# A change to a kernel

A Trainium2 kernel in Tile. Each change is traced through the code before it is run; then its result is given, and at the end why.

## The reference

~~~python
import numpy as np
import jax
import jax.numpy as jnp
def _softmax(x, axis=-1):
    return jax.nn.softmax(x, axis=axis)
def _gelu(x):
    return jax.nn.gelu(x, approximate=True)
def _silu(x):
    return jax.nn.silu(x)
def _sigmoid(x):
    return jax.nn.sigmoid(x)
def _layernorm(x, axis=-1, eps=1e-5):
    m = jnp.mean(x, axis=axis, keepdims=True)
    v = jnp.var(x, axis=axis, keepdims=True)
    return (x - m) / jnp.sqrt(v + eps)
def _scatter_add(tgt, idx, src, axis=0):
    return tgt.at[idx].add(src)
def _segment_sum(src, seg, n):
    return jax.ops.segment_sum(src, seg, n)
kernel_name = 'mk_conv_preact_d2_conv_nchw48_bc757a'
def setup_inputs(seed: int = 0):
    np.random.seed(seed)
    _w = jnp.asarray
    def _rec_inputs():
        import jax
        import jax.numpy as jnp
        _gk = jax.random.key(seed)
        x = -0.0004039 + 1 * jax.random.normal(jax.random.fold_in(_gk, 1), (32, 48, 64, 128), jnp.float32)
        return x
    x = _rec_inputs()
    def _L0_conv_setup():
        import jax, jax.numpy as jnp
        import numpy as np
        B, C, H, W = (32, 48, 64, 128)
        K = 5
        def _conv1d(x, w, b):
            y = jax.lax.conv_general_dilated(x, w, window_strides=(1,), padding=[(2, 2)], dimension_numbers=('NCH', 'OIH', 'NCH'))
            return y + b[None, :, None]
        key = jax.random.key(seed)
        ks = jax.random.split(key, 7)
        s = 0.02
        return {'x': jax.random.normal(ks[0], (B, C, H, W), dtype=jnp.float32), 'down_w': jax.random.normal(ks[1], (C, C, K), dtype=jnp.float32) * s, 'down_b': jax.random.normal(ks[2], (C,), dtype=jnp.float32) * s, 'right_w': jax.random.normal(ks[3], (C, C, K), dtype=jnp.float32) * s, 'right_b': jax.random.normal(ks[4], (C,), dtype=jnp.float32) * s, 'left_w': jax.random.normal(ks[5], (C, C, K), dtype=jnp.float32) * s, 'left_b': jax.random.normal(ks[6], (C,), dtype=jnp.float32) * s}
    _L0_conv_all = _L0_conv_setup()
    _L0_conv_in = {k: v for k, v in _L0_conv_all.items() if k in ('down_w', 'down_b', 'right_w', 'right_b', 'left_w', 'left_b', )}
    del _L0_conv_all
    def _L1_conv_setup():
        import jax, jax.numpy as jnp
        import numpy as np
        B, C, H, W = (32, 48, 64, 128)
        K = 5
        def _conv1d(x, w, b):
            y = jax.lax.conv_general_dilated(x, w, window_strides=(1,), padding=[(2, 2)], dimension_numbers=('NCH', 'OIH', 'NCH'))
            return y + b[None, :, None]
        key = jax.random.key(seed)
        ks = jax.random.split(key, 7)
        s = 0.02
        return {'x': jax.random.normal(ks[0], (B, C, H, W), dtype=jnp.float32), 'down_w': jax.random.normal(ks[1], (C, C, K), dtype=jnp.float32) * s, 'down_b': jax.random.normal(ks[2], (C,), dtype=jnp.float32) * s, 'right_w': jax.random.normal(ks[3], (C, C, K), dtype=jnp.float32) * s, 'right_b': jax.random.normal(ks[4], (C,), dtype=jnp.float32) * s, 'left_w': jax.random.normal(ks[5], (C, C, K), dtype=jnp.float32) * s, 'left_b': jax.random.normal(ks[6], (C,), dtype=jnp.float32) * s}
    _L1_conv_all = _L1_conv_setup()
    _L1_conv_in = {k: v for k, v in _L1_conv_all.items() if k in ('down_w', 'down_b', 'right_w', 'right_b', 'left_w', 'left_b', )}
    del _L1_conv_all
    return {
        "x": x,
        "L0_conv_down_w": _L0_conv_in["down_w"],
        "L0_conv_down_b": _L0_conv_in["down_b"],
        "L0_conv_right_w": _L0_conv_in["right_w"],
        "L0_conv_right_b": _L0_conv_in["right_b"],
        "L0_conv_left_w": _L0_conv_in["left_w"],
        "L0_conv_left_b": _L0_conv_in["left_b"],
        "L1_conv_down_w": _L1_conv_in["down_w"],
        "L1_conv_down_b": _L1_conv_in["down_b"],
        "L1_conv_right_w": _L1_conv_in["right_w"],
        "L1_conv_right_b": _L1_conv_in["right_b"],
        "L1_conv_left_w": _L1_conv_in["left_w"],
        "L1_conv_left_b": _L1_conv_in["left_b"],
    }
def reference(x, L0_conv_down_w, L0_conv_down_b, L0_conv_right_w, L0_conv_right_b, L0_conv_left_w, L0_conv_left_b, L1_conv_down_w, L1_conv_down_b, L1_conv_right_w, L1_conv_right_b, L1_conv_left_w, L1_conv_left_b):
    import jax
    import jax.numpy as jnp
    def _L0_conv_ref(x, down_w, down_b, right_w, right_b, left_w, left_b):
        import jax, jax.numpy as jnp
        import numpy as np
        B, C, H, W = (32, 48, 64, 128)
        K = 5
        def _conv1d(x, w, b):
            y = jax.lax.conv_general_dilated(x, w, window_strides=(1,), padding=[(2, 2)], dimension_numbers=('NCH', 'OIH', 'NCH'))
            return y + b[None, :, None]
        Bb, Cc, Hh, Ww = x.shape
        def step(w, b):
            def f(carry, inp):
                nxt = inp + _conv1d(carry, w, b)
                return (nxt, nxt)
            return f
        xs = jnp.moveaxis(x, 2, 0)
        d0 = xs[0]
        _, d_rest = jax.lax.scan(step(down_w, down_b), d0, xs[1:])
        D = jnp.concatenate([d0[None], d_rest], 0)
        seq = jnp.concatenate([D[Hh - 3::-1], D[Hh - 1:Hh]], 0)
        u0 = D[Hh - 1]
        _, u_rest = jax.lax.scan(step(down_w, down_b), u0, seq)
        U = jnp.concatenate([u0[None], u_rest], 0)[::-1]
        ws = jnp.moveaxis(jnp.moveaxis(U, 0, 2), 3, 0)
        r0 = ws[0]
        _, r_rest = jax.lax.scan(step(right_w, right_b), r0, ws[1:])
        R = jnp.concatenate([r0[None], r_rest], 0)
        l0 = R[Ww - 1]
        _, l_rest = jax.lax.scan(step(left_w, left_b), l0, R[Ww - 2::-1])
        L = jnp.concatenate([l0[None], l_rest], 0)[::-1]
        return jnp.moveaxis(L, 0, 3)
    def _L1_conv_ref(x, down_w, down_b, right_w, right_b, left_w, left_b):
        import jax, jax.numpy as jnp
        import numpy as np
        B, C, H, W = (32, 48, 64, 128)
        K = 5
        def _conv1d(x, w, b):
            y = jax.lax.conv_general_dilated(x, w, window_strides=(1,), padding=[(2, 2)], dimension_numbers=('NCH', 'OIH', 'NCH'))
            return y + b[None, :, None]
        Bb, Cc, Hh, Ww = x.shape
        def step(w, b):
            def f(carry, inp):
                nxt = inp + _conv1d(carry, w, b)
                return (nxt, nxt)
            return f
        xs = jnp.moveaxis(x, 2, 0)
        d0 = xs[0]
        _, d_rest = jax.lax.scan(step(down_w, down_b), d0, xs[1:])
        D = jnp.concatenate([d0[None], d_rest], 0)
        seq = jnp.concatenate([D[Hh - 3::-1], D[Hh - 1:Hh]], 0)
        u0 = D[Hh - 1]
        _, u_rest = jax.lax.scan(step(down_w, down_b), u0, seq)
        U = jnp.concatenate([u0[None], u_rest], 0)[::-1]
        ws = jnp.moveaxis(jnp.moveaxis(U, 0, 2), 3, 0)
        r0 = ws[0]
        _, r_rest = jax.lax.scan(step(right_w, right_b), r0, ws[1:])
        R = jnp.concatenate([r0[None], r_rest], 0)
        l0 = R[Ww - 1]
        _, l_rest = jax.lax.scan(step(left_w, left_b), l0, R[Ww - 2::-1])
        L = jnp.concatenate([l0[None], l_rest], 0)[::-1]
        return jnp.moveaxis(L, 0, 3)
    def _gn(v, G=16, eps=1e-5):
        B_, C_, H_, W_ = v.shape
        g = v.reshape(B_, G, C_ // G, H_, W_)
        m = jnp.mean(g, axis=(2, 3, 4), keepdims=True)
        s = jnp.var(g, axis=(2, 3, 4), keepdims=True)
        return ((g - m) / jnp.sqrt(s + eps)).reshape(v.shape)
    def _ln_c(v, eps=1e-6):
        m = jnp.mean(v, axis=1, keepdims=True)
        s = jnp.var(v, axis=1, keepdims=True)
        return (v - m) / jnp.sqrt(s + eps)
    def _ln_t(v, eps=1e-5):
        m = jnp.mean(v, axis=-1, keepdims=True)
        s = jnp.var(v, axis=-1, keepdims=True)
        return (v - m) / jnp.sqrt(s + eps)
    def _to_tokens(v):
        B_, C_, H_, W_ = v.shape
        return v.reshape(B_, C_, H_ * W_).transpose(0, 2, 1)
    def _from_tokens(t, like):
        B_, C_, H_, W_ = like.shape
        return t.transpose(0, 2, 1).reshape(B_, C_, H_, W_)
    x = x + _L0_conv_ref(_gn(x), L0_conv_down_w, L0_conv_down_b, L0_conv_right_w, L0_conv_right_b, L0_conv_left_w, L0_conv_left_b)
    x = x + _L1_conv_ref(_gn(x), L1_conv_down_w, L1_conv_down_b, L1_conv_right_w, L1_conv_right_b, L1_conv_left_w, L1_conv_left_b)
    return x
~~~

## The kernel

This version passes the check below.

~~~python
from contextlib import ExitStack
import concourse.bass as bass
import concourse.tile as tile
from concourse import mybir
from concourse._compat import with_exitstack
F32 = mybir.dt.float32
AF = mybir.ActivationFunctionType
ALU = mybir.AluOpType
C = 48
ODD = 64
P = ODD + C
TAPS = 5
GROUPS = 16
GN_EPS = 1e-5
SIDES = (slice(0, C), slice(ODD, ODD + C))
GB = 8
HB = GB // 2
E8 = 8
FULL = 128
NG = E8 * C // FULL
SHIFT = 20
CH = 2
RB = 8
DOWN, RIGHT, LEFT = range(3)
LOADS = tuple(slice(a, b) for a, b in ((0, 4), (4, 12), (12, 20))) + tuple(
    slice(a, min(a + 8, 64)) for a in range(20, 64, 8)
)
EARLY = 3
PRODUCTS = (
    (0, 0, 0),
    (0, 1, 0),
    (1, 0, 0),
    (1, 1, 0),
    (2, 0, -1),
    (2, 1, 0),
    (1, 2, 0),
    (0, 2, 1),
    (2, 2, 0),
)
def pieces():
    for e in range(E8):
        lo = C * e
        while lo < C * (e + 1):
            hi = min(C * (e + 1), (lo // FULL + 1) * FULL)
            yield e, lo - C * e, hi - C * e, lo // FULL, lo % FULL
            lo = hi
PIECES = tuple(pieces())
@with_exitstack
def kernel_body(
    ctx: ExitStack,
    tc: tile.TileContext,
    x: bass.AP,
    w: bass.AP,
    bias: bass.AP,
    mask: bass.AP,
    out: bass.AP,
):
    nc = tc.nc
    B, _, H, W = x.shape
    HP = H // 2
    NK = W // E8
    N = NK * GB
    ROW = NG * N
    PAIR = W * GB
    NGRP = B // GB
    NCH = HP // CH
    cpool = ctx.enter_context(tc.tile_pool(name="cpool", bufs=1))
    stat_pool = ctx.enter_context(tc.tile_pool(name="stat", bufs=2))
    dram = ctx.enter_context(tc.tile_pool(name="dram", bufs=1, space=bass.MemoryType.DRAM))
    ps_row = ctx.enter_context(
        tc.tile_pool(name="ps_row", bufs=1, space=bass.MemoryType.PSUM)
    )
    ps_col = ctx.enter_context(
        tc.tile_pool(name="ps_col", bufs=2, space=bass.MemoryType.PSUM)
    )
    ps_stat = ctx.enter_context(
        tc.tile_pool(name="ps_stat", bufs=1, space=bass.MemoryType.PSUM)
    )
    def const(shape, name):
        return cpool.tile(shape, F32, tag=name, name=name)
    arena = const([FULL, SHIFT * ROW + HP * PAIR], "arena")
    wd = const([FULL, len(PRODUCTS), FULL], "wd")
    wc = const([P, 2, 3, P], "wc")
    bd = const([FULL, 2, NG], "bd")
    bc = const([P, 2, 3], "bc")
    mask_sb = const([P, P], "mask_sb")
    maskp = const([P, NG, FULL], "maskp")
    last = const([FULL, ROW], "last")
    nats = [const([P, CH, PAIR], f"nat{i}") for i in range(2)]
    perms = [const([P, CH, PAIR], f"perm{i}") for i in range(2)]
    stages = [
        [dram.tile([H, C, PAIR], F32, tag=f"{k}{g}", name=f"{k}{g}") for g in range(NGRP)]
        for k in ("xin", "mid")
    ]
    rows = arena[:, 0 : H * ROW].rearrange("p (h o n) -> p h o n", h=H, o=NG)
    cols = arena[0:P, SHIFT * ROW :].rearrange(
        "p (q e k b) -> p q e k b", q=HP, e=E8, k=NK
    )
    nc.gpsimd.memset(arena[32:64], 0.0)
    for t in nats + perms:
        nc.vector.memset(t[32:64], 0.0)
    nc.vector.memset(wd, 0.0)
    nc.scalar.dma_start(mask_sb, mask)
    nc.scalar.dma_start(bc, bias)
    for e, c0, c1, o, p0 in PIECES:
        nc.scalar.dma_start(bd[p0 : p0 + c1 - c0, :, o], bias[c0:c1, :, DOWN])
        nc.scalar.dma_start(maskp[:, o, p0 : p0 + c1 - c0], mask[:, c0:c1])
    def load_row_weights(layer: int, eng):
        for eo, a0, a1, o, m0 in PIECES:
            for k in range(TAPS):
                shift, ei = divmod(eo + k - TAPS // 2, E8)
                d, si = divmod(k, 2)
                for e, c0, c1, i, p0 in PIECES:
                    if e == ei:
                        eng.dma_start(
                            wd[
                                p0 : p0 + c1 - c0,
                                PRODUCTS.index((i, o, shift)),
                                m0 : m0 + a1 - a0,
                            ],
                            w[SIDES[si], layer, DOWN, d, SIDES[0]][c0:c1, a0:a1],
                        )
    def load_col_weights(layer: int, eng):
        eng.dma_start(wc, w[:, layer, RIGHT : LEFT + 1])
    def stat_tile(n, name, key):
        return stat_pool.tile([P, n], F32, tag=name, name=f"{name}_{key}")
    def collect(st, j: int, t, key: str):
        for b in range(GB):
            nc.vector.bn_stats(st[:, b, j, :], t[:, b])
    def scaling(st, key: str):
        mv = stat_tile(2 * GB, "mv", key).rearrange("p (b k) -> p b k", k=2)
        for b in range(GB):
            nc.vector.bn_aggr(mv[:, b], st[:, b].rearrange("p j k -> p (j k)"))
        ps = ps_stat.tile([FULL, NG + 1, 2 * GB], F32, tag="ps_stat", name=f"ps_{key}")
        nc.tensor.matmul(ps[0:P, NG, 0:GB], mask_sb, mv[:, :, 0], start=True, stop=True)
        pair = stat_tile(2 * GB, "pair", key)
        nc.vector.tensor_copy(pair[:, 0:GB], mv[:, :, 0])
        dev = stat_tile(GB, "dev", key)
        nc.vector.tensor_tensor(dev, mv[:, :, 0], ps[0:P, NG, 0:GB], ALU.subtract)
        sq = stat_tile(GB, "sq", key)
        nc.vector.tensor_tensor(sq, dev, dev, ALU.mult)
        nc.vector.tensor_tensor(pair[:, GB:], sq, mv[:, :, 1], ALU.add)
        for o in range(NG):
            nc.tensor.matmul(ps[:, o], maskp[:, o], pair, start=True, stop=True)
        def small(name, bufs=None):
            t = stat_pool.tile(
                [FULL, NG * GB], F32, tag=name, name=f"{name}_{key}", bufs=bufs
            )
            return t.rearrange("p (o b) -> p o b", o=NG)
        var = small("var")
        nc.vector.tensor_scalar(var, ps[:, 0:NG, GB:], GN_EPS, None, ALU.add)
        mean = small("mean")
        nc.vector.tensor_copy(mean, ps[:, 0:NG, 0:GB])
        std = small("std")
        nc.scalar.activation(std, var, AF.Sqrt)
        r0 = small("r0")
        nc.vector.reciprocal(r0, std)
        t0 = small("t0")
        nc.vector.tensor_tensor(t0, var, r0, ALU.mult)
        t1 = small("t1")
        nc.vector.tensor_tensor(t1, t0, r0, ALU.mult)
        t2 = small("t2")
        nc.vector.tensor_scalar(t2, t1, -0.5, 1.5, ALU.mult, ALU.add)
        scale = small("scale", 2 * NGRP)
        nc.vector.tensor_tensor(scale, r0, t2, ALU.mult)
        offset = small("offset", 2 * NGRP)
        nc.vector.scalar_tensor_tensor(offset, mean, -1.0, scale, ALU.mult, ALU.mult)
        return scale, offset
    def prepare(g: int):
        st = stat_pool.tile([P, GB, NCH, 6], F32, tag="st", name=f"st_x{g}", bufs=1)
        for j in range(NCH):
            nat, perm = nats[j % 2], perms[j % 2]
            h0 = 2 * CH * j
            nat = nat.rearrange("p r n -> p (r n)").rearrange("p (b n) -> p b n", b=GB)
            for s in range(2):
                h = h0 + s * CH
                nc.sync.dma_start(
                    nat[SIDES[s]],
                    x[g * GB : (g + 1) * GB, :, h : h + CH].rearrange(
                        "b c h w -> c b (h w)"
                    ),
                )
            collect(st, j, nat, f"x{g}_{j}")
            nat = nat.rearrange("p b (r k e) -> p r e k b", r=CH, e=E8)
            perm5 = perm.rearrange("p r (e k b) -> p r e k b", e=E8, k=NK)
            for r in range(CH):
                nc.gpsimd.tensor_copy(perm5[:, r], nat[:, r])
            for s in range(2):
                h = h0 + s * CH
                nc.sync.dma_start(
                    stages[0][g][h : h + CH].rearrange("h c n -> c h n"), perm[SIDES[s]]
                )
            yield
        return scaling(st, f"x{g}")
    def fetch(layer: int, g: int, j: int, scale, offset):
        hs = LOADS[j]
        src = stages[layer][g][hs].rearrange("h c (e n) -> e c h n", e=E8)
        for e, c0, c1, o, p0 in PIECES:
            nc.sync.dma_start(rows[p0 : p0 + c1 - c0, hs, o], src[e][c0:c1])
        view = rows[:, hs].rearrange("p h o (k b) -> p o b h k", b=GB)
        for o in range(NG):
            for b in range(GB):
                nc.scalar.activation(
                    view[:, o, b],
                    view[:, o, b],
                    AF.Identity,
                    bias=offset[:, o, b : b + 1],
                    scale=scale[:, o, b : b + 1],
                )
    def hand_over(j: int):
        qs = slice(RB // 2 * j, RB // 2 * (j + 1))
        for r in range(2):
            src = rows[:, RB * j : RB * (j + 1)].rearrange("p (q r) o n -> r o p q n", r=2)
            dst = cols[SIDES[r], qs].rearrange("p q e k b -> e p q (k b)")
            for e, c0, c1, o, p0 in PIECES:
                nc.sync.dma_start(dst[e][c0:c1], src[r, o][p0 : p0 + c1 - c0])
    def residual(layer: int, g: int, q: int, i: int, st):
        nat, perm = nats[i % 2], perms[i % 2]
        src = stages[layer][g].rearrange("(q r) c n -> r c q n", r=2)
        for r in range(2):
            nc.sync.dma_start(nat[SIDES[r]], src[r, :, q : q + CH])
        res = cols[:, q : q + CH].rearrange("p q e k b -> p q (e k b)")
        if layer == 0:
            nc.gpsimd.tensor_tensor(res, res, nat, ALU.add)
            dst = stages[1][g].rearrange("(q r) c n -> r c q n", r=2)
            for r in range(2):
                nc.sync.dma_start(dst[r, :, q : q + CH], res[SIDES[r]])
            collect(
                st,
                i,
                cols[:, q : q + CH].rearrange("p q e k b -> p b (q e k)"),
                f"m{g}_{i}",
            )
        else:
            for t in range(CH):
                nc.gpsimd.tensor_tensor(
                    perm[:, t].rearrange("p (b k e) -> p b k e", b=GB, k=NK),
                    cols[:, q + t].rearrange("p e k b -> p b k e"),
                    nat[:, t].rearrange("p (e k b) -> p b k e", e=E8, k=NK),
                    ALU.add,
                )
                for r in range(2):
                    nc.sync.dma_start(
                        out[g * GB : (g + 1) * GB, :, 2 * (q + t) + r].rearrange(
                            "b c w -> c b w"
                        ),
                        perm[SIDES[r], t].rearrange("p (b w) -> p b w", b=GB),
                    )
    def row_step(layer: int, key: str, prev, inp, dst):
        ps = [
            ps_row.tile([FULL, N], F32, tag=f"row{o}", name=f"row{o}_{key}")
            for o in range(NG)
        ]
        left = [sum(1 for p in PRODUCTS if p[1] == o) for o in range(NG)]
        seen = [0] * NG
        for n, (i, o, s) in enumerate(PRODUCTS):
            seen[o] += 1
            a, b = max(0, -s) * GB, N - max(0, s) * GB
            nc.tensor.matmul(
                ps[o][:, a:b],
                wd[:, n],
                prev[:, i, a + s * GB : b + s * GB],
                start=seen[o] == 1,
                stop=seen[o] == left[o],
            )
            if seen[o] == left[o]:
                nc.vector.scalar_tensor_tensor(
                    dst[:, o], ps[o], bd[:, layer, o : o + 1], inp[:, o], ALU.add, ALU.add
                )
    def col_step(layer: int, way: int, half: int, key: str, v0: int, v1: int):
        def col(v):
            k, e = divmod(v, E8)
            return cols[:, :, e, k, half * HB : (half + 1) * HB]
        prev, dst = col(v0), col(v1)
        ps = ps_col.tile([P, HP, HB], F32, tag=f"col{half}", name=f"col_{key}")
        wt = wc[:, way - RIGHT]
        nc.tensor.matmul(ps, wt[:, 1], prev, start=True, stop=False)
        nc.tensor.matmul(
            ps[:, 1:HP], wt[:, 0], prev[:, 0 : HP - 1], start=False, stop=False
        )
        nc.tensor.matmul(
            ps[:, 0 : HP - 1], wt[:, 2], prev[:, 1:HP], start=False, stop=True
        )
        nc.vector.scalar_tensor_tensor(
            dst, ps, bc[:, layer, way : way + 1], dst, ALU.add, ALU.add
        )
    passes = [(layer, g) for layer in range(2) for g in range(NGRP)]
    coeffs = {}
    mid_stats = {}
    def drive(gen, key):
        coeffs[key] = yield from gen
    def drain(n: int):
        layer, g = passes[n]
        st = None
        if layer == 0:
            st = stat_pool.tile([P, GB, NCH, 6], F32, tag="st", name=f"st_m{g}", bufs=1)
        first = (H - SHIFT) * ROW // (CH * PAIR) + 1
        order = list(range(first)) + list(range(NCH - 1, first - 1, -1))
        loads = list(range(EARLY, len(LOADS))) if n + 1 < len(passes) else []
        for i, j in enumerate(order):
            residual(layer, g, CH * j, i, st)
            free = SHIFT + (i + 1) * CH * PAIR // ROW
            while loads and (i >= first or LOADS[loads[0]].stop <= free):
                fetch(*passes[n + 1], loads.pop(0), *coeffs[passes[n + 1]])
            yield
        if layer == 0:
            coeffs[1, g] = scaling(st, f"m{g}")
    def scans(n: int):
        layer, g = passes[n]
        key = f"{layer}{g}"
        for h in range(1, H):
            row_step(layer, f"{key}d{h}", rows[:, h - 1], rows[:, h], rows[:, h])
            yield "down", h
        nc.gpsimd.tensor_copy(last, rows[:, H - 1].rearrange("p o n -> p (o n)"))
        end = last.rearrange("p (o n) -> p o n", o=NG)
        for h in range(H - 2, -1, -1):
            row_step(
                layer, f"{key}u{h}", rows[:, h + 1], rows[:, h - 1] if h else end, rows[:, h]
            )
            if h % RB == 0:
                hand_over(h // RB)
            yield "up", h
        for v in range(1, W):
            for half in range(2):
                col_step(layer, RIGHT, half, f"{key}r{v}{half}", v - 1, v)
            yield "right", v
        for v in range(W - 2, -1, -1):
            for half in range(2):
                col_step(layer, LEFT, half, f"{key}l{v}{half}", v + 1, v)
            yield "left", v
    load_row_weights(0, nc.scalar)
    load_col_weights(0, nc.scalar)
    for _ in drive(prepare(0), (0, 0)):
        pass
    for j in range(len(LOADS)):
        fetch(0, 0, j, *coeffs[0, 0])
    for n, (layer, g) in enumerate(passes):
        nxt = passes[n + 1] if n + 1 < len(passes) else None
        left_over = drain(n - 1) if n else None
        ahead = None
        if nxt and nxt[0] == 0:
            ahead = drive(prepare(nxt[1]), nxt)
        for stage, i in scans(n):
            if stage in ("down", "up") and left_over:
                t = i if stage == "down" else 2 * H - 2 - i
                due = t % 2 == 0 if t <= 18 else t % 6 == 0
                if due and next(left_over, "end") == "end":
                    left_over = None
            if stage == "right":
                if ahead and i % 7 == 0 and next(ahead, "end") == "end":
                    ahead = None
                if i == 1 and nxt and nxt[0] != layer:
                    load_row_weights(nxt[0], nc.sync)
            if stage == "left" and nxt and i % 32 == 31 and i < 96:
                fetch(*nxt, 2 - i // 32, *coeffs[nxt])
        if nxt and nxt[0] != layer:
            load_col_weights(nxt[0], nc.sync)
    for _ in drain(len(passes) - 1):
        pass
_WAYS = ("down", "right", "left")
def _weights(np, inputs):
    w = np.zeros((P, 2, 3, 3, P), np.float32)
    b = np.zeros((P, 2, 3), np.float32)
    for layer in range(2):
        for way, name in enumerate(_WAYS):
            taps = np.asarray(inputs[f"L{layer}_conv_{name}_w"]).transpose(2, 1, 0)
            bias = np.asarray(inputs[f"L{layer}_conv_{name}_b"])
            for so in range(2):
                b[SIDES[so], layer, way] = bias
                for si in range(2):
                    for d in range(3):
                        k = 2 * (d - 1) + si - so + TAPS // 2
                        if 0 <= k < TAPS:
                            w[SIDES[si], layer, way, d, SIDES[so]] = taps[k]
    return w, b
def _group_mask(np):
    group = np.full(P, -1)
    for s in SIDES:
        group[s] = np.arange(C) // (C // GROUPS)
    same = (group[:, None] == group[None, :]) & (group[:, None] >= 0)
    return np.where(same, np.float32(GROUPS / (2 * C)), np.float32(0))
def kernel(**inputs):
    import numpy as np
    import concourse.bacc as bacc
    from concourse.bass_utils import run_bass_kernel_spmd
    x = np.ascontiguousarray(inputs["x"])
    w, b = _weights(np, inputs)
    arrays = {"in_x": x, "in_w": w, "in_b": b, "in_mask": _group_mask(np)}
    nc = bacc.Bacc("TRN2", target_bir_lowering=False, num_devices=1)
    args = [
        nc.dram_tensor(name, a.shape, mybir.dt.from_np(a.dtype), kind="ExternalInput").ap()
        for name, a in arrays.items()
    ]
    args.append(nc.dram_tensor("out_0", x.shape, F32, kind="ExternalOutput").ap())
    with tile.TileContext(nc) as tc:
        kernel_body(tc, *args)
    r = run_bass_kernel_spmd(nc, [arrays], core_ids=[0])
    return r.results[0]["out_0"]
~~~

## The check

Each version is built for the chip and then run in the instruction-level simulator with its race detector on. The run must end, and the outputs must be finite and agree with the reference within bounds. A version can fail by a data race, a semaphore race, a deadlock, NaN or inf, wrong values, a read of memory that it has not written, or a refusal by the build. The simulator fills memory that was never written with NaN and refuses most reads of bytes that still belong to an earlier tile. Tile gives a tile its slot at its first write; tiles of one tag take their slots in the order in which the code first writes them, while other ready work may be reordered; a deadlock over slots is found when the kernel is built. The race detector takes semaphore waits and drains, with what follows from them, as order. Queue order serves between TensorE's matmuls and transposes, except in the row-tile case below; on another engine it does not order a compute instruction's write after an earlier compute instruction's read, whatever the distance. It also counts as data races, when nothing orders them, two engines on one PSUM bank and 32-partition quadrant, reads included; two matmuls from different row tiles of one tiling mode into one bank and quadrant; and two Pool instructions in which different Q7 cores both read or both write the same 16 partitions, the cores being counted from each operand's start partition. A wait on an engine's compute instruction covers its earlier compute instructions. Most reads of SBUF or PSUM bytes last written under another tensor's name are refused, padding included.

## Change 1, to the kernel above

~~~diff
--- before.py
+++ after.py
@@ -26,6 +26,7 @@
     slice(a, min(a + 8, 64)) for a in range(20, 64, 8)
 )
 EARLY = 3
+SPLITS = {4: 8, 2: 4, 0: 2}
 PRODUCTS = (
     (0, 0, 0),
     (0, 1, 0),
@@ -96,7 +97,7 @@
     cols = arena[0:P, SHIFT * ROW :].rearrange(
         "p (q e k b) -> p q e k b", q=HP, e=E8, k=NK
     )
-    nc.gpsimd.memset(arena[32:64], 0.0)
+    nc.gpsimd.memset(arena[32:64, H * ROW + 7 * CH * PAIR :], 0.0)
     for t in nats + perms:
         nc.vector.memset(t[32:64], 0.0)
     nc.vector.memset(wd, 0.0)
@@ -123,23 +124,61 @@
     def load_col_weights(layer: int, eng):
         eng.dma_start(wc, w[:, layer, RIGHT : LEFT + 1])
     def stat_tile(n, name, key):
-        return stat_pool.tile([P, n], F32, tag=name, name=f"{name}_{key}")
-    def collect(st, j: int, t, key: str):
-        for b in range(GB):
-            nc.vector.bn_stats(st[:, b, j, :], t[:, b])
-    def scaling(st, key: str):
-        mv = stat_tile(2 * GB, "mv", key).rearrange("p (b k) -> p b k", k=2)
-        for b in range(GB):
-            nc.vector.bn_aggr(mv[:, b], st[:, b].rearrange("p j k -> p (j k)"))
+        bufs = 1 if n > 2 * GB else None
+        return stat_pool.tile([P, n], F32, tag=name, name=f"{name}_{key}", bufs=bufs)
+    class Moments:
+        def __init__(self, parts: int, n: int, key: str):
+            self.T, self.n, self.key = parts, n, key
+            mean = stat_tile(GB * parts, f"mean{parts}", key)
+            dev2 = stat_tile(GB * parts, f"dev2{parts}", key)
+            self.mean = mean.rearrange("p (b t) -> p b t", t=parts)
+            self.dev2 = dev2.rearrange("p (b t) -> p b t", t=parts)
+    def collect(mo, t: int, views, key: str):
+        bs = slice(min(views), max(views) + 1)
+        for b, view in views.items():
+            nc.scalar.activation(
+                view, view, AF.Identity, accum_out=mo.mean[:, b, t : t + 1]
+            )
+        neg = stat_tile(GB, "neg", key)
+        nc.gpsimd.tensor_scalar(neg[:, bs], mo.mean[:, bs, t], -1.0 / mo.n, None, ALU.mult)
+        nc.gpsimd.tensor_scalar(
+            mo.mean[:, bs, t], mo.mean[:, bs, t], 1.0 / mo.n, None, ALU.mult
+        )
+        for b, view in views.items():
+            nc.scalar.activation(
+                view,
+                view,
+                AF.Square,
+                bias=neg[:, b : b + 1],
+                accum_out=mo.dev2[:, b, t : t + 1],
+            )
+    def scaling(mo):
+        key, T = mo.key, mo.T
         ps = ps_stat.tile([FULL, NG + 1, 2 * GB], F32, tag="ps_stat", name=f"ps_{key}")
-        nc.tensor.matmul(ps[0:P, NG, 0:GB], mask_sb, mv[:, :, 0], start=True, stop=True)
         pair = stat_tile(2 * GB, "pair", key)
-        nc.vector.tensor_copy(pair[:, 0:GB], mv[:, :, 0])
-        dev = stat_tile(GB, "dev", key)
-        nc.vector.tensor_tensor(dev, mv[:, :, 0], ps[0:P, NG, 0:GB], ALU.subtract)
-        sq = stat_tile(GB, "sq", key)
+        if T > 1:
+            total = stat_tile(GB, "total", key)
+            nc.vector.tensor_reduce(total, mo.mean, mybir.AxisListType.X, ALU.add)
+            nc.vector.tensor_scalar(pair[:, 0:GB], total, 1.0 / T, None, ALU.mult)
+        else:
+            nc.vector.tensor_copy(pair[:, 0:GB], mo.mean[:, :, 0])
+        nc.tensor.matmul(ps[0:P, NG, 0:GB], mask_sb, pair[:, 0:GB], start=True, stop=True)
+        mean_p = stat_tile(GB, "mean_p", key)
+        nc.vector.tensor_copy(mean_p, ps[0:P, NG, 0:GB])
+        dev = stat_tile(GB * T, f"dev{T}", key).rearrange("p (b t) -> p b t", t=T)
+        nc.vector.tensor_tensor(
+            dev, mo.mean, mean_p.unsqueeze(2).to_broadcast([P, GB, T]), ALU.subtract
+        )
+        sq = stat_tile(GB * T, f"sq{T}", key).rearrange("p (b t) -> p b t", t=T)
         nc.vector.tensor_tensor(sq, dev, dev, ALU.mult)
-        nc.vector.tensor_tensor(pair[:, GB:], sq, mv[:, :, 1], ALU.add)
+        all_sq = stat_tile(GB * T, f"all{T}", key).rearrange("p (b t) -> p b t", t=T)
+        nc.vector.scalar_tensor_tensor(all_sq, mo.dev2, 1.0 / mo.n, sq, ALU.mult, ALU.add)
+        if T > 1:
+            total2 = stat_tile(GB, "total2", key)
+            nc.vector.tensor_reduce(total2, all_sq, mybir.AxisListType.X, ALU.add)
+            nc.vector.tensor_scalar(pair[:, GB:], total2, 1.0 / T, None, ALU.mult)
+        else:
+            nc.vector.tensor_copy(pair[:, GB:], all_sq[:, :, 0])
         for o in range(NG):
             nc.tensor.matmul(ps[:, o], maskp[:, o], pair, start=True, stop=True)
         def small(name, bufs=None):
@@ -166,10 +205,44 @@
         offset = small("offset", 2 * NGRP)
         nc.vector.scalar_tensor_tensor(offset, mean, -1.0, scale, ALU.mult, ALU.mult)
         return scale, offset
+    def input_moments(g: int):
+        parts, n = 2, H * W // 4
+        mo = Moments(parts, n, f"x{g}")
+        coeffs[0, g] = mo
+        for b in range(GB):
+            for t in range(parts):
+                tile_ = perms[t].rearrange("p r n -> p (r n)")
+                flat = x[g * GB + b].rearrange("c (s t h) w -> s t c (h w)", s=2, t=parts)
+                for s in range(2):
+                    nc.sync.dma_start(tile_[SIDES[s]], flat[s, t])
+                collect(mo, t, {b: tile_}, f"x{g}_{b}{t}")
+                yield
+        coeffs[0, g] = scaling(mo)
+    def result_moments(g: int):
+        mo = Moments(NCH, W * CH, f"m{g}")
+        src = stages[1][g].rearrange("(q r) c n -> r c q n", r=2)
+        for j in range(NCH):
+            t = perms[j % 2]
+            for r in range(2):
+                nc.sync.dma_start(t[SIDES[r]], src[r, :, CH * j : CH * (j + 1)])
+            view = t.rearrange("p q (n b) -> p b (q n)", b=GB)
+            collect(mo, j, {b: view[:, b] for b in range(GB)}, f"m{g}_{j}")
+            yield
+        coeffs[1, g] = scaling(mo)
     def prepare(g: int):
-        st = stat_pool.tile([P, GB, NCH, 6], F32, tag="st", name=f"st_x{g}", bufs=1)
+        first = g == 0
+        if first:
+            at = H * ROW + 7 * CH * PAIR
+            st = arena[0:P, at : at + GB * NCH * 6].rearrange(
+                "p (b j k) -> p b j k", b=GB, j=NCH
+            )
         for j in range(NCH):
             nat, perm = nats[j % 2], perms[j % 2]
+            if first and j >= 2:
+                at = H * ROW + CH * PAIR * (j - 2 if j < 9 else j - 16)
+                nat = arena[0:P, at : at + CH * PAIR].rearrange("p (r n) -> p r n", r=CH)
+                eng = nc.vector if j % 2 else nc.gpsimd
+                eng.memset(nat[32:64], 0.0)
             h0 = 2 * CH * j
             nat = nat.rearrange("p r n -> p (r n)").rearrange("p (b n) -> p b n", b=GB)
             for s in range(2):
@@ -180,7 +253,9 @@
                         "b c h w -> c b (h w)"
                     ),
                 )
-            collect(st, j, nat, f"x{g}_{j}")
+            if first:
+                for b in range(GB):
+                    nc.vector.bn_stats(st[:, b, j, :], nat[:, b])
             nat = nat.rearrange("p b (r k e) -> p r e k b", r=CH, e=E8)
             perm5 = perm.rearrange("p r (e k b) -> p r e k b", e=E8, k=NK)
             for r in range(CH):
@@ -191,12 +266,19 @@
                     stages[0][g][h : h + CH].rearrange("h c n -> c h n"), perm[SIDES[s]]
                 )
             yield
-        return scaling(st, f"x{g}")
+        if first:
+            mo = Moments(1, 1, "x0")
+            mv = stat_tile(2 * GB, "mv", "x0").rearrange("p (b k) -> p b k", k=2)
+            for b in range(GB):
+                nc.vector.bn_aggr(mv[:, b], st[:, b].rearrange("p j k -> p (j k)"))
+            nc.vector.tensor_copy(mo.mean[:, :, 0], mv[:, :, 0])
+            nc.vector.tensor_copy(mo.dev2[:, :, 0], mv[:, :, 1])
+            coeffs[0, 0] = scaling(mo)
     def fetch(layer: int, g: int, j: int, scale, offset):
         hs = LOADS[j]
         src = stages[layer][g][hs].rearrange("h c (e n) -> e c h n", e=E8)
         for e, c0, c1, o, p0 in PIECES:
-            nc.sync.dma_start(rows[p0 : p0 + c1 - c0, hs, o], src[e][c0:c1])
+            nc.scalar.dma_start(rows[p0 : p0 + c1 - c0, hs, o], src[e][c0:c1])
         view = rows[:, hs].rearrange("p h o (k b) -> p o b h k", b=GB)
         for o in range(NG):
             for b in range(GB):
@@ -207,30 +289,25 @@
                     bias=offset[:, o, b : b + 1],
                     scale=scale[:, o, b : b + 1],
                 )
-    def hand_over(j: int):
-        qs = slice(RB // 2 * j, RB // 2 * (j + 1))
+    def hand_over(h0: int, h1: int):
+        qs = slice(h0 // 2, h1 // 2)
         for r in range(2):
-            src = rows[:, RB * j : RB * (j + 1)].rearrange("p (q r) o n -> r o p q n", r=2)
+            eng = nc.scalar if r and h1 <= RB else nc.sync
+            src = rows[:, h0:h1].rearrange("p (q r) o n -> r o p q n", r=2)
             dst = cols[SIDES[r], qs].rearrange("p q e k b -> e p q (k b)")
             for e, c0, c1, o, p0 in PIECES:
-                nc.sync.dma_start(dst[e][c0:c1], src[r, o][p0 : p0 + c1 - c0])
-    def residual(layer: int, g: int, q: int, i: int, st):
+                eng.dma_start(dst[e][c0:c1], src[r, o][p0 : p0 + c1 - c0])
+    def residual(layer: int, g: int, q: int, i: int):
         nat, perm = nats[i % 2], perms[i % 2]
         src = stages[layer][g].rearrange("(q r) c n -> r c q n", r=2)
         for r in range(2):
             nc.sync.dma_start(nat[SIDES[r]], src[r, :, q : q + CH])
-        res = cols[:, q : q + CH].rearrange("p q e k b -> p q (e k b)")
         if layer == 0:
-            nc.gpsimd.tensor_tensor(res, res, nat, ALU.add)
+            res = cols[:, q : q + CH].rearrange("p q e k b -> p q (e k b)")
+            nc.gpsimd.tensor_tensor(nat, res, nat, ALU.add)
             dst = stages[1][g].rearrange("(q r) c n -> r c q n", r=2)
             for r in range(2):
-                nc.sync.dma_start(dst[r, :, q : q + CH], res[SIDES[r]])
-            collect(
-                st,
-                i,
-                cols[:, q : q + CH].rearrange("p q e k b -> p b (q e k)"),
-                f"m{g}_{i}",
-            )
+                nc.sync.dma_start(dst[r, :, q : q + CH], nat[SIDES[r]])
         else:
             for t in range(CH):
                 nc.gpsimd.tensor_tensor(
@@ -246,6 +323,44 @@
                         ),
                         perm[SIDES[r], t].rearrange("p (b w) -> p b w", b=GB),
                     )
+    def last_residual(g: int, part: int):
+        kn = NK // 4
+        ks = slice(part * kn, (part + 1) * kn)
+        nq = 4 * CH
+        for i, q in enumerate(range(0, HP, nq)):
+            nat, perm = nats[i % 2], perms[i % 2]
+            nat = nat.rearrange("p r n -> p (r n)").rearrange(
+                "p (q e n) -> p q e n", q=nq, e=E8
+            )
+            perm = perm.rearrange("p r n -> p (r n)").rearrange("p (q n) -> p q n", q=nq)
+            for t in range(nq):
+                for r in range(2):
+                    nc.sync.dma_start(
+                        nat[SIDES[r], t],
+                        stages[1][g][2 * (q + t) + r].rearrange(
+                            "c (e k b) -> c e k b", e=E8, k=NK
+                        )[:, :, ks],
+                    )
+            for t in range(nq):
+                eng = nc.vector if part == 0 and t % 3 else nc.gpsimd
+                eng.tensor_tensor(
+                    perm[:, t].rearrange("p (b k e) -> p b k e", b=GB, k=kn),
+                    cols[:, q + t, :, ks].rearrange("p e k b -> p b k e"),
+                    nat[:, t].rearrange("p e (k b) -> p b k e", k=kn),
+                    ALU.add,
+                )
+                for r in range(2):
+                    dma = nc.scalar if part == 0 and r else nc.sync
+                    dma.dma_start(
+                        out[
+                            g * GB : (g + 1) * GB,
+                            :,
+                            2 * (q + t) + r,
+                            part * kn * E8 : (part + 1) * kn * E8,
+                        ].rearrange("b c w -> c b w"),
+                        perm[SIDES[r], t].rearrange("p (b w) -> p b w", b=GB),
+                    )
+            yield
     def row_step(layer: int, key: str, prev, inp, dst):
         ps = [
             ps_row.tile([FULL, N], F32, tag=f"row{o}", name=f"row{o}_{key}")
@@ -286,25 +401,18 @@
         )
     passes = [(layer, g) for layer in range(2) for g in range(NGRP)]
     coeffs = {}
-    mid_stats = {}
-    def drive(gen, key):
-        coeffs[key] = yield from gen
     def drain(n: int):
         layer, g = passes[n]
-        st = None
-        if layer == 0:
-            st = stat_pool.tile([P, GB, NCH, 6], F32, tag="st", name=f"st_m{g}", bufs=1)
+        nxt = passes[n + 1]
         first = (H - SHIFT) * ROW // (CH * PAIR) + 1
         order = list(range(first)) + list(range(NCH - 1, first - 1, -1))
-        loads = list(range(EARLY, len(LOADS))) if n + 1 < len(passes) else []
+        loads = list(range(EARLY, len(LOADS)))
         for i, j in enumerate(order):
-            residual(layer, g, CH * j, i, st)
+            residual(layer, g, CH * j, i)
             free = SHIFT + (i + 1) * CH * PAIR // ROW
             while loads and (i >= first or LOADS[loads[0]].stop <= free):
-                fetch(*passes[n + 1], loads.pop(0), *coeffs[passes[n + 1]])
+                fetch(*nxt, loads.pop(0), *coeffs[nxt])
             yield
-        if layer == 0:
-            coeffs[1, g] = scaling(st, f"m{g}")
     def scans(n: int):
         layer, g = passes[n]
         key = f"{layer}{g}"
@@ -317,8 +425,10 @@
             row_step(
                 layer, f"{key}u{h}", rows[:, h + 1], rows[:, h - 1] if h else end, rows[:, h]
             )
-            if h % RB == 0:
-                hand_over(h // RB)
+            if h % RB == 0 and h:
+                hand_over(h, h + RB)
+            elif h in SPLITS:
+                hand_over(h, SPLITS[h])
             yield "up", h
         for v in range(1, W):
             for half in range(2):
@@ -330,33 +440,63 @@
             yield "left", v
     load_row_weights(0, nc.scalar)
     load_col_weights(0, nc.scalar)
-    for _ in drive(prepare(0), (0, 0)):
+    for _ in prepare(0):
         pass
     for j in range(len(LOADS)):
         fetch(0, 0, j, *coeffs[0, 0])
+    def advance(gens, name):
+        if name in gens and next(gens[name], "end") == "end":
+            del gens[name]
+    side = {}
     for n, (layer, g) in enumerate(passes):
         nxt = passes[n + 1] if n + 1 < len(passes) else None
-        left_over = drain(n - 1) if n else None
-        ahead = None
+        if n:
+            side["drain"] = drain(n - 1)
         if nxt and nxt[0] == 0:
-            ahead = drive(prepare(nxt[1]), nxt)
+            side["moments"] = input_moments(nxt[1])
+        elif n == NGRP - 1:
+            side["moments"] = result_moments(0)
         for stage, i in scans(n):
-            if stage in ("down", "up") and left_over:
+            if stage in ("down", "up"):
                 t = i if stage == "down" else 2 * H - 2 - i
-                due = t % 2 == 0 if t <= 18 else t % 6 == 0
-                if due and next(left_over, "end") == "end":
-                    left_over = None
+                if (t % 3 == 0) if t <= 27 else t % 6 == 0:
+                    advance(side, "drain")
+                if t % 7 == 1:
+                    advance(side, "moments")
             if stage == "right":
-                if ahead and i % 7 == 0 and next(ahead, "end") == "end":
-                    ahead = None
-                if i == 1 and nxt and nxt[0] != layer:
-                    load_row_weights(nxt[0], nc.sync)
-            if stage == "left" and nxt and i % 32 == 31 and i < 96:
-                fetch(*nxt, 2 - i // 32, *coeffs[nxt])
+                if i == 1:
+                    while "drain" in side:
+                        advance(side, "drain")
+                    while "moments" in side:
+                        advance(side, "moments")
+                    if nxt and nxt[0] == 0:
+                        side["prepare"] = prepare(nxt[1])
+                    if NGRP - 1 <= n < 2 * NGRP - 2:
+                        side["moments"] = result_moments(n + 2 - NGRP)
+                    if nxt and nxt[0] != layer:
+                        load_row_weights(nxt[0], nc.sync)
+                if i % 7 == 0:
+                    advance(side, "prepare")
+                if i % 15 == 0:
+                    advance(side, "moments")
+            if stage == "left":
+                if i == W - 2:
+                    while "prepare" in side:
+                        advance(side, "prepare")
+                if nxt and i % 32 == 31 and i < 96:
+                    fetch(*nxt, 2 - i // 32, *coeffs[nxt])
+                if i % 15 == 0:
+                    advance(side, "moments")
+                if not nxt and i % 32 == 0:
+                    side["last"] = last_residual(g, i // 32)
+                if not nxt and i % 8 == 0:
+                    advance(side, "last")
+        while "moments" in side:
+            advance(side, "moments")
+        while "last" in side:
+            advance(side, "last")
         if nxt and nxt[0] != layer:
             load_col_weights(nxt[0], nc.sync)
-    for _ in drain(len(passes) - 1):
-        pass
 _WAYS = ("down", "right", "left")
 def _weights(np, inputs):
     w = np.zeros((P, 2, 3, 3, P), np.float32)
~~~

### Trace

1. The diff, in order.
- `SPLITS` is new. The arena gap memset shrinks to columns `H*ROW+7*CH*PAIR` onward.
- `stat_tile` takes one buffer when n > 16. `Moments`, `collect` and `scaling` are rewritten: ScalarE sums into `mean{parts}` and `dev2{parts}`, plus new tags `neg`, `total`, `mean_p`, `dev{T}`, `sq{T}`, `all{T}`, `total2`.
- `input_moments` and `result_moments` are new generators over `perms`.
- `prepare(0)` uses arena windows as `nat`, and `st` moves into the arena.
- `fetch` DMAs go to the scalar queue. `hand_over` takes row bounds.
- `residual` in layer 0 now writes its sum into `nat` instead of `res`.
- `last_residual` is new. `drain`, `scans` and the driver are rescheduled through `side`.

2. Sizes: ROW=384, PAIR=1024, N=128, NG=3, NCH=16, NGRP=4. The arena has 7680+32768=40448 floats, or 161792 B. The other constants are wd 4608, wc 2688, bd and bc 32+32 padded, mask 448, maskp 1536, last 1536, nats 16384, perms 16384. The sum is 205440 B.
Stat tags:
- parts 1: 128. parts 2: 256. parts 16 (one buffer): 1024.
- neg 64, pair 128, total 64, total2 64, mean_p 64, mv 128.
- dev/sq/all: T=1 192, T=2 384, T=16 1536.
- small: 7·96·2=1344, and scale/offset 1536.

That is 6912 B. The total is 212352 B against about 212,800 B, so it fits with about 450 B left. The tags `dev2` (T=2) and `dev22` (Moments) do not collide.

3. Does the reduced memset leave gap partitions 48..63 of the arena unwritten? Cols spans 7680..40448. Rows (128 partitions) write 0..24576. Windows j=2..8 lie at 24576+2048·(0..6), ending at 38912, and each gets `eng.memset(nat[32:64], 0.0)`. The explicit memset covers 38912..40448. `st` takes 38912..39680 of it and leaves finite statistics there. Windows j=9..15 start at 10240 and end at 24576. Every byte is written under the name arena, so this closes.

4. `hand_over` splits: h=4 gives rows 4..8, h=2 gives 2..4, h=0 gives 0..2. Multiples of 8 above 0 give whole blocks. Rows 4..8 land at 9728..11776, which is old rows 25..30, already handed over. Block 32..40 lands at 24064..28160, touching rows 62 and 63, also handed over. This closes.

5. Coefficient timing. `input_moments(1..3)` runs in passes 0..2 and is exhausted by right i=1. `result_moments(0)` runs in pass 3; `stages[1][0]` was written by drain(0) in pass 1. `result_moments(1)` (pass 3, right) reads what drain(1) wrote in pass 2, and 2 and 3 follow in passes 4 and 5. Each is exhausted by the end of its pass, before `fetch(*nxt, ...)` of the following one. `last_residual` parts 3, 2, 1, 0 start at i=96, 64, 32, 0, when columns 32·part upward are final. There are four chunks each, and four advances each for parts 3, 2 and 1; part 0 gets one advance at i=0 and is finished by the `while "last" in side` loop. This closes.

6. Which partitions do the moment passes touch? `input_moments` DMAs only `tile_[SIDES[s]]`, partitions 0..47 and 64..111. `collect` runs `nc.scalar.activation(view, view, AF.Identity, ...)` and then `AF.Square` with `bias=neg` in place over all 112. The gap 48..63 is never refreshed by the DMA, so each collect replaces v there by (v−mean)². Is the gap zero every time?

7. Pass 0: `prepare(0)` copies `perm5[:, r] <- nat[:, r]` over all P from nats with a zeroed gap, so the perm gap is 0. `input_moments(1)` keeps 0: sum 0, neg 0, square 0. `prepare(1)` also copies 0, because no drain has run. In pass 1, `input_moments(2)` still sees 0.

8. Pass 1 runs drain(0). `nc.gpsimd.tensor_tensor(nat, res, nat, ALU.add)` covers all 112 partitions. Is the gap of `res` zero? Cols shares columns 7680..24576 with rows, whose PIECES fill all 128 partitions with real data. `hand_over` writes only SIDES, and the earlier zeros there are overwritten by `fetch` and `row_step`. `col_step` adds zero weights' product and a zero bias in the gap, leaving the old row values. So chunks 0..8 (first=9) have gap values of normalised scan data, magnitude about 1: each scan step has gain about 0.02·√240 ≈ 0.31, so the values stay near unit variance.

9. The nat DMA refreshes only SIDES, so the gap of nat accumulates. nat0 receives chunks 0, 2, 4, 6, 8 and nat1 receives 1, 3, 5, 7. The spread is about 2.2 to 2.4. Chunks 15..9 add mostly zero there, besides the finite `st` leftovers.

10. Pass 1, right: `prepare(2)` does not re-zero the nat gap, since `eng.memset` needs `first and j >= 2`. Its copy writes nat0's gap into perms[0] and nat1's into perms[1]. The perm gap is now nonzero on entry to pass 2.

11. Pass 2: nxt=(0,3), so `input_moments(3)` collects on perms[0] eight times (b=0..7, t=0), with n=64·128/4=2048, the tile's own length. The largest gap deviation over 16·2048 elements is about 10.
- b=0: about 1e2, mean about 6.
- b=1: about 9e3.
- b=2: about 8e7.
- b=3: about 6e15.
- b=4: about 4e31.
- b=5: about 1e63, beyond fp32, so inf.
- b=6: sum inf, neg −inf, and inf−inf gives NaN.

A starting value somewhat smaller delays this by one trip, and two remain. perms[1] behaves alike.

12. Do the zero mask rows protect the result? `scaling` runs `nc.tensor.matmul(ps[0:P, NG, 0:GB], mask_sb, pair[:, 0:GB], ...)`, which contracts over all 112 partitions, gap included. Zero times inf or NaN is NaN, so every group's mean for that batch becomes NaN, and `maskp` repeats this for the variance. `scale` and `offset` of (0,3) are NaN, and `fetch` spreads them over rows, then through every later scan. In the version before, layer 0 added into `res`, nats kept a zero gap and no operation squared a buffer in place, so the gap stayed finite there.

13. Remaining places. Operands of GpSimd `tensor_scalar` and `tensor_tensor` are all SBUF. VectorE `tensor_tensor` on `ps` first passes through `mean_p`, so at most one PSUM input appears. The two inputs in `last_residual` both start at partition 0. `result_moments` views merge (q n) as 2·128 with stride 8, n=256, which is legal. Semaphores are generated by the framework and buffers are visible to it. No cycle over one-buffer tags appears: `mean16` of m0 has its last read in `scaling`, before m1's first write.

14. Weighing: nothing found at build or ordering. The space total is tight but inside. The gap overflow follows from the printed lines on every schedule, through real data dependences, and first appears as inf in the Square results of `input_moments(3)`, then NaN in the coefficients. The forecast is a failure by inf/NaN.

Verdict before the run: it produces NaN or inf (chance of passing: 4 in 100).

### Result

The version produced NaN or inf.

~~~text
NonfiniteError: dt.float32@perm1_83_set:[[2048, 112], [1, 2048]]_acted has 32768 nonfinite elements, 14.285714285714285%
~~~

## Trying a fix

Steps 6 to 11 found this fault. The message's 32768 nonfinite elements are 16 gap partitions of 2048 columns in `perm1`, and 16 of 112 partitions is its 14.2857 per cent. `result_moments` squares in place likewise. The fix gives both generators a fresh finite gap for every tile.

~~~diff
--- before.py
+++ after.py
@@ -214,4 +214,5 @@
                 tile_ = perms[t].rearrange("p r n -> p (r n)")
                 flat = x[g * GB + b].rearrange("c (s t h) w -> s t c (h w)", s=2, t=parts)
+                nc.vector.memset(tile_[32:64], 0.0)
                 for s in range(2):
                     nc.sync.dma_start(tile_[SIDES[s]], flat[s, t])
@@ -224,4 +225,5 @@
         for j in range(NCH):
             t = perms[j % 2]
+            nc.vector.memset(t[32:64], 0.0)
             for r in range(2):
                 nc.sync.dma_start(t[SIDES[r]], src[r, :, CH * j : CH * (j + 1)])
~~~

Each tile enters `collect` with gap zeros, so its sums and squares stay zero whatever `nats` accumulated. The DMA rewrites partitions 32 to 47 after the memset, and Tile orders that overlap. VectorE avoids a Pool write whose cores are counted from partition 32. No space is added. The additions in `residual` leave only bounded gap values. The remaining risk is a later race or wrong value that the stopped run had not reached, which seems modest. Chance of passing: 86 in 100.

The patched version passed the check.

The run confirms that zeroing the gap before each tile's DMAs clears the fault, and shows no later race or wrong value; the patched version was not run on a chip. It cures the fault and keeps the change whole, at the price of one VectorE memset per tile, which also waits for the tile's last use. The `result_moments` hunk was not tested alone. The additions in `residual` could also be kept out of the gap of `nats`; that was not run.

## Why change 1 failed

The deciding rule is code arithmetic: a lane that no DMA refreshes is squared in place on every trip, and in fp32 repeated squaring of deviations well above 1 ends in inf after enough trips.

Before the change, `residual` in layer 0 added into `res`, so the gap of `nats` stayed zero, and `collect` only read its tile through `bn_stats`. A chip would be harmed too: `mask_sb` and `maskp` contract over the gap, and zero times inf or NaN is NaN (not run).

The trace in hindsight. The forecast was right. Steps 6 to 12 decided it, and steps 8 to 11 followed the gap from `res` to the overflow.

Step 8 is false in "So chunks 0..8 (first=9) have gap values": rows end at 24576 and chunk 8 starts at 24064, so only 512 of its 2048 floats per partition hold row data.

Step 11's "perms[1] behaves alike" is a guess. Chunk 15 (38400..40448) contains `st` (38912..39680) and is added at i=9 into nat1. If those leftovers include element counts, perms[1] starts larger and likely overflows about a trip earlier, which would fit the message naming `perm1`; the layout of `bn_stats` is not printed.

The failing run settles the gap overflow, not the trip number. The patched version, which allocates nothing more, shows that the tiles of step 2 fit, and that the check finds no fault in the ordering of steps 3 to 5 and 13.

To carry over. When a statistics pass becomes an in-place square on a reused buffer, check the padding partitions that the DMA does not refresh, and whether a changed write target has made them nonzero; zero mask weights do not stop inf or NaN.
